# Attention/MoE block kernel: MoE tiles packed into six batches, softmax-max work packed into the first 12 units and its transpose moved into the unit loop, output combines respread

A Trainium2 kernel in raw Bass, reviewed for correctness before it was run.

## The reference

~~~python
import numpy as np
import jax
import jax.numpy as jnp
def _softmax(x, axis=-1):
    return jax.nn.softmax(x, axis=axis)
def _gelu(x):
    return jax.nn.gelu(x, approximate=True)
def _silu(x):
    return jax.nn.silu(x)
def _sigmoid(x):
    return jax.nn.sigmoid(x)
def _layernorm(x, axis=-1, eps=1e-05):
    m = jnp.mean(x, axis=axis, keepdims=True)
    v = jnp.var(x, axis=axis, keepdims=True)
    return (x - m) / jnp.sqrt(v + eps)
def _scatter_add(tgt, idx, src, axis=0):
    return tgt.at[idx].add(src)
def _segment_sum(src, seg, n):
    return jax.ops.segment_sum(src, seg, n)
kernel_name = 'mk_prb_d1_jaxref_r8_47442a'
def setup_inputs(seed: int=0):
    np.random.seed(seed)
    _w = jnp.asarray
    def _L0_attn_setup():
        import jax, jax.numpy as jnp
        import numpy as np
        B, N, D_MODEL, H = (4, 256, 128, 16)
        key = jax.random.key(seed)
        k1, k2, k3 = jax.random.split(key, 3)
        x = jax.random.normal(k1, (B, N, D_MODEL), dtype=jnp.float32)
        Wqkv = jax.random.normal(k2, (3 * D_MODEL, D_MODEL), dtype=jnp.float32) * 0.02
        bqkv = jnp.zeros((3 * D_MODEL,), dtype=jnp.float32)
        Wo = jax.random.normal(k3, (D_MODEL, D_MODEL), dtype=jnp.float32) * 0.02
        bo = jnp.zeros((D_MODEL,), dtype=jnp.float32)
        return {'x': x, 'Wqkv': Wqkv, 'bqkv': bqkv, 'Wo': Wo, 'bo': bo}
    _L0_attn_in = _L0_attn_setup()
    def _L0_ffn_setup():
        import jax, jax.numpy as jnp
        import numpy as np
        B, S, E, H, NE, TOP_K = (4, 256, 128, 256, 8, 2)
        key = jax.random.key(seed)
        ks = jax.random.split(key, 5)
        s = 0.02
        return {'x': jax.random.normal(ks[0], (B, S, E), jnp.float32), 'w1': jax.random.normal(ks[1], (NE, E, H), jnp.float32) * s, 'b1': jnp.zeros((NE, H), jnp.float32), 'w2': jax.random.normal(ks[2], (NE, H, H), jnp.float32) * s, 'b2': jnp.zeros((NE, H), jnp.float32), 'w3': jax.random.normal(ks[3], (NE, H, E), jnp.float32) * s, 'b3': jnp.zeros((NE, E), jnp.float32), 'gate_w': jax.random.normal(ks[4], (E, NE), jnp.float32) * s, 'gate_b': jnp.zeros((NE,), jnp.float32)}
    _L0_ffn_in = _L0_ffn_setup()
    _d = {'L0_attn_x': _L0_attn_in['x'], 'L0_attn_Wqkv': _L0_attn_in['Wqkv'], 'L0_attn_bqkv': _L0_attn_in['bqkv'], 'L0_attn_Wo': _L0_attn_in['Wo'], 'L0_attn_bo': _L0_attn_in['bo'], 'L0_ffn_w1': _L0_ffn_in['w1'], 'L0_ffn_b1': _L0_ffn_in['b1'], 'L0_ffn_w2': _L0_ffn_in['w2'], 'L0_ffn_b2': _L0_ffn_in['b2'], 'L0_ffn_w3': _L0_ffn_in['w3'], 'L0_ffn_b3': _L0_ffn_in['b3'], 'L0_ffn_gate_w': _L0_ffn_in['gate_w'], 'L0_ffn_gate_b': _L0_ffn_in['gate_b']}
    _x0 = _d['L0_attn_x']
    _d['L0_attn_x'] = jax.random.normal(jax.random.fold_in(jax.random.key(seed), 1), (16, 512, 128), dtype=_x0.dtype)
    del _x0
    return _d
def reference(L0_attn_x, L0_attn_Wqkv, L0_attn_bqkv, L0_attn_Wo, L0_attn_bo, L0_ffn_w1, L0_ffn_b1, L0_ffn_w2, L0_ffn_b2, L0_ffn_w3, L0_ffn_b3, L0_ffn_gate_w, L0_ffn_gate_b):
    def _L0_attn_ref(x, Wqkv, bqkv, Wo, bo):
        import jax, jax.numpy as jnp
        import numpy as np
        B, N, D_MODEL, H = (4, 256, 128, 16)
        b, n, _ = x.shape
        qkv = x @ Wqkv.T + bqkv
        qkv = qkv.reshape(b, n, H, -1).transpose(0, 2, 1, 3)
        q, k, v = jnp.split(qkv, 3, axis=-1)
        scale = k.shape[-1] ** 0.5
        scores = jnp.einsum('bhqd,bhkd->bhqk', q, k) / scale
        attn = jax.nn.softmax(scores, axis=-1)
        out = jnp.einsum('bhqk,bhkd->bhqd', attn, v)
        out = out.transpose(0, 2, 1, 3).reshape(b, n, -1)
        return out @ Wo.T + bo
    def _L0_ffn_ref(x, w1, b1, w2, b2, w3, b3, gate_w, gate_b):
        import jax, jax.numpy as jnp
        import numpy as np
        B, S, E, H, NE, TOP_K = (4, 256, 128, 256, 8, 2)
        gate_weights = jax.nn.softmax(x @ gate_w + gate_b, axis=-1)
        topk_vals, topk_idx = jax.lax.top_k(gate_weights, TOP_K)
        h = jax.nn.gelu(jnp.einsum('bse,neh->bsnh', x, w1) + b1, approximate=False)
        h = jax.nn.gelu(jnp.einsum('bsnh,nhk->bsnk', h, w2) + b2, approximate=False)
        expert_out = jnp.einsum('bsnh,nhe->bsne', h, w3) + b3
        gathered = jnp.take_along_axis(expert_out, topk_idx[..., None], axis=2)
        return jnp.sum(topk_vals[..., None] * gathered, axis=2)
    x = L0_attn_x
    xn = _layernorm(x, axis=-1)
    x = x + _L0_attn_ref(xn, L0_attn_Wqkv, L0_attn_bqkv, L0_attn_Wo, L0_attn_bo) + _L0_ffn_ref(xn, L0_ffn_w1, L0_ffn_b1, L0_ffn_w2, L0_ffn_b2, L0_ffn_w3, L0_ffn_b3, L0_ffn_gate_w, L0_ffn_gate_b)
    return x
_drawn_inputs = setup_inputs
def setup_inputs(seed=0):
    import zlib
    import numpy as np
    out = dict(_drawn_inputs(seed))
    spreads = {'L0_attn_bqkv': (0.0, 0.357),
     'L0_attn_bo': (0.0, 0.1),
     'L0_ffn_b1': (0.0, 0.8),
     'L0_ffn_b2': (0.0, 0.8),
     'L0_ffn_b3': (0.0, 0.334),
     'L0_ffn_gate_b': (0.0, 0.474)}
    factors = {'L0_attn_Wqkv': 8.0,
     'L0_ffn_w1': 8.0,
     'L0_ffn_w2': 8.0,
     'L0_ffn_w3': 8.0,
     'L0_ffn_gate_w': 2.89}
    for name, (base, spread) in spreads.items():
        noise = np.random.default_rng([zlib.crc32(name.encode()), seed]).standard_normal(out[name].shape)
        drawn = base * np.exp(spread * noise) if base else spread * noise
        out[name] = jnp.asarray(drawn.astype(out[name].dtype))
    for name, factor in factors.items():
        out[name] = (out[name] * factor).astype(out[name].dtype)
    return out
~~~

## The kernel before

This version passed the check below.

Parts that the change does not touch are left out, as marked.

~~~python
import concourse.bass as bass
from concourse import mybir
from contextlib import ExitStack
F32, BF16, I32, U32 = mybir.dt.float32, mybir.dt.bfloat16, mybir.dt.int32, mybir.dt.uint32
ALU, ACT, AX = mybir.AluOpType, mybir.ActivationFunctionType, mybir.AxisListType
P = 128
HEADS, HD = 16, 8
NB, SEQ, D = 16, 512, 128
CH = SEQ // P
TILES = NB * CH
NE, HID = 8, 256
SPLITS = 3
STACK = SPLITS * SPLITS * HD
SROWS = STACK + SPLITS
QUAD = 4
UNITS = HEADS // QUAD * CH
VW = 9 * HEADS + 24
SLOT = 256
ETILES = 72
WCOLS = HID + 2 * HID + 2 * D + D + 4
W2AT, W3AT, B3AT, BIAT = HID, 3 * HID, 3 * HID + 2 * D, 3 * HID + 3 * D
MOE0, MOE1, PER = 4, 12, 9
assert (MOE1 - MOE0) * PER == ETILES and ETILES * SLOT >= 2 * NB * SEQ + NE * (SLOT - 1)
EPS = 1e-5
SCALE = 1.0 / float(HD) ** 0.5
def build_block_kernel(nc, x, wq, wk, wv, wo, bq, bk, bv, bo, gate_w, gate_b, wall, ident, tri, iota, prio, out):
    with ExitStack() as ctx:
        def sb(name, shape, dt=F32):
            return ctx.enter_context(nc.sbuf_tensor(name, shape, dt))
        def sem(name):
            return ctx.enter_context(nc.semaphore(name))
        xn = sb("xn", [P, TILES, D])
        wq_s, wk_s, wv_s, wo_s = (sb(n, [P, P]) for n in ("wq_s", "wk_s", "wv_s", "wo_s"))
        bq_s, bk_s = sb("bq_s", [P, 1]), sb("bk_s", [P, 1])
# ... lines 35 to 48 left out
        v_s = [sb(f"v_s{i}", [P, CH, VW]) for i in range(2)]
        probs = sb("probs", [P, CH, QUAD, SEQ])
        mx, mr = sb("mx", [P, CH, HEADS]), sb("mr", [P, CH, HEADS])
        mparts = sb("mparts", [P, CH, SPLITS * HEADS], BF16)
        mT = sb("mT", [SPLITS * HEADS, SEQ], BF16)
        ot = sb("ot", [P, HEADS // QUAD, SEQ])
        rden, att = sb("rden", [P, CH, HEADS]), sb("att", [P, CH, D])
        attT, xres = sb("attT", [P, SEQ]), sb("xres", [P, CH, D])
# ... lines 57 to 69 left out
        wide = [w_e[i][:, k * SEQ:(k + 1) * SEQ] for i in range(3) for k in range(2)] + [flat(h2)]
        zeros = flat(h1)
        pair_b = flat(xs[0]).bitcast(BF16)
        tri_b, ones_b = flat(xs[1])[:, 0:64].bitcast(BF16), flat(xs[1])[:, 64:128].bitcast(BF16)
        tri_f = flat(xs[2])[:, 0:P]
        gathered = [w_e[i][:, 0:2 * CH * D].rearrange("p (k d) -> p k d", d=D) for i in range(2)]
        outbuf = [w_e[2][:, i * CH * D:(i + 1) * CH * D].rearrange("p (c d) -> p c d", d=D) for i in range(2)]
        psS = ctx.enter_context(nc.psum_tensor("psS", [P, 4, 512], F32))
        psM = ctx.enter_context(nc.psum_tensor("psM", [P, 2, 512], F32))
        psV = ctx.enter_context(nc.psum_tensor("psV", [P, 512], F32))
        psX = ctx.enter_context(nc.psum_tensor("psX", [P, 512], F32))
        first_banks = [psM[:, 0, :], psM[:, 1, :], psX[:, :], psS[:, 3, :]]
        psMT = psV[:, 0:256].bitcast(BF16)
        stack_d = nc.dram_tensor("stack_rows", [2, 2, HEADS, STACK, SEQ], BF16, kind="Internal").ap()
        max_d = nc.dram_tensor("max_rows", [2, SPLITS * HEADS, SEQ], BF16, kind="Internal").ap()
        xs_d = nc.dram_tensor("slot_rows", [ETILES * SLOT, D], F32, kind="Internal").ap()
        ys_d = nc.dram_tensor("slot_outs", [ETILES * SLOT, D], F32, kind="Internal").ap()
        xs_v = xs_d.rearrange("(n p c) d -> n p (c d)", p=P, c=2)
        ys_v = ys_d.rearrange("(n p c) d -> n p (c d)", p=P, c=2)
        x_v = x.rearrange("b (p c) d -> b p (c d)", c=CH)
        out_v = out.rearrange("b (p c) d -> b p (c d)", c=CH)
        LN_GROUPS = 4
        s_const, s_zero, s_cst, s_zset = sem("s_const"), sem("s_zero"), sem("s_cst"), sem("s_zset")
        s_ones = sem("s_ones")
        ROWS = 16 * 2 * SPLITS
        CLEAR = 8 * P
        CONSTANTS = 16 * 14
# ... lines 97 to 107 left out
        s_part, s_rows = sem("s_part"), sem("s_rows")
        s_stack = [[sem(f"s_stack{i}{q}") for q in range(HEADS // QUAD)] for i in range(2)]
        s_vp, s_v = sem("s_vp"), sem("s_v")
        s_mxmm, s_mx, s_mp = sem("s_mxmm"), sem("s_mx"), sem("s_mp")
        s_mt, s_mT, s_mw, s_mrow = sem("s_mt"), sem("s_mT"), sem("s_mw"), sem("s_mrow")
        s_st, s_exp, s_pvu, s_ot = sem("s_st"), sem("s_exp"), sem("s_pvu"), sem("s_ot")
        s_outt, s_rd, s_norm = sem("s_outt"), sem("s_rd"), sem("s_norm")
        s_att, s_attT, s_wo = sem("s_att"), sem("s_attT"), sem("s_wo")
        s_xres, s_xb, s_res = sem("s_xres"), sem("s_xb"), sem("s_res")
        s_scat = sem("s_scat")
        s_w = [sem(f"s_w{i}") for i in range(3)]
        s_xs = [sem(f"s_xs{i}") for i in range(3)]
        s_yst = [sem(f"s_yst{i}") for i in range(3)]
        s_xt, s_xT, s_h1m, s_h1 = sem("s_xt"), sem("s_xT"), sem("s_h1m"), sem("s_h1")
        s_h2m, s_h2, s_ym, s_y = sem("s_h2m"), sem("s_h2"), sem("s_ym"), sem("s_y")
        s_gath = [sem(f"s_gath{i}") for i in range(2)]
        s_out = [sem(f"s_out{i}") for i in range(2)]
        AHEAD = 1
        s_half, s_comb = sem("s_half"), sem("s_comb")
        s_settled = sem("s_settled")
        AUX = ["pv_last", "xq_turn", "xv_turn", "max_turn", "q_proj", "v_proj", "k_proj",
               "out0", "out1", "out2", "out3", "att_turn", "wo"]
        def between(b, moe):
            aux = [(a, None) for a in AUX]
            if isinstance(b, int) and b + 3 >= NB:
                aux = [a for a in aux if a[0] not in ("xq_turn", "q_proj", "k_proj")]
            if isinstance(b, int) and b + 1 >= NB:
                aux = [a for a in aux if a[0] not in ("xv_turn", "max_turn", "v_proj")]
            if not moe:
                return aux
            steps = [aux.pop(0), ("slot_turn", 0), aux.pop(0), ("slot_turn", 1), ("up", 0), aux.pop(0), aux.pop(0)]
            for t in range(PER):
                steps.append(("mid", t))
                if t + 1 < PER:
                    steps.append(("up", t + 1))
                if t + 2 < PER:
                    steps.append(("slot_turn", t + 2))
                steps += [aux.pop(0)] if aux else []
                steps.append(("down", t))
            return steps + aux
        def settle(eng):
            eng.sem_inc(s_settled, 1)
        def has_qk(b):
            return not isinstance(b, int) or b + 3 < NB
        def has_next(b):
            return not isinstance(b, int) or b + 1 < NB
        COMBINED = {12: range(0, 5), 13: range(5, 10), 14: range(10, 14), 15: range(14, 15)}
        def combined(b):
            return COMBINED.get(b, range(0)) if isinstance(b, int) else range(0)
        def batches(eng, body, loop_first=True):
            if loop_first:
                with eng.Fori(0, MOE0 // 2) as i:
                    for par in range(2):
                        body(2 * i + par, i, par, False)
            else:
                for b in range(MOE0):
                    body(b, b // 2, b % 2, False)
            with eng.Fori(MOE0 // 2, MOE1 // 2) as i:
                for par in range(2):
                    body(2 * i + par, i, par, True)
            for b in range(MOE1, NB):
                body(b, b // 2, b % 2, False)
        block = ctx.enter_context(nc.Block())
        @block.sync
        def _(sp):
# ... lines 173 to 182 left out
            for b in range(4, NB, 2):
                sp.dma_start(xn[:, CH * b:CH * (b + 2), :].rearrange("p (b c) d -> p b (c d)", c=CH),
                             x_v[b:b + 2].rearrange("b p k -> p b k")).then_inc(s_x[b // 4], 16)
            def clear(first, last):
                for r in range(first * CLEAR, last * CLEAR, CLEAR):
                    sp.dma_start(xs_d[r:r + CLEAR, :].rearrange("(p r) d -> p (r d)", p=P)
                                 .rearrange("p (i k) -> p i k", i=2),
                                 zeros[:, None, :].to_broadcast([P, 2, SEQ])).then_inc(s_zero, 16)
            def write_rows(g, pair, par, parts=parts):
                sp.wait_ge(s_part, 8 * (g + 1))
                settle(sp)
                if not isinstance(g, int) or g >= 2:
                    for q in range(HEADS // QUAD):
                        sp.wait_ge(s_stack[par][q], 32 * pair)
                for i in range(SPLITS):
                    for side in range(2):
# ... lines 199 to 203 left out
            def read_rows(par, q):
                for side, stack in ((0, qstack), (1, kstack)):
                    sp.dma_start(stack[par][0:STACK, QUAD * q:QUAD * (q + 1), :],
                                 stack_d[side, par, QUAD * q:QUAD * (q + 1)].rearrange("h r t -> r h t")).then_inc(s_stack[par][q], 16)
            def write_max(g, par):
                sp.wait_ge(s_mT, g + 1)
                sp.dma_start(max_d[par], mT[:, :]).then_inc(s_mw, 16)
            def read_max(g, par):
                sp.wait_ge(s_mw, 16 * (g + 1))
                sp.dma_start(qstack[par][STACK:SROWS, :, :],
# ... lines 214 to 224 left out
            for g in range(3):
                write_rows(g, g // 2, g % 2, first_parts[g])
                if g < 2:
                    sp.wait_ge(s_rows, ROWS * (g + 1))
                    sp.wait_ge(s_ones, 2 * (g + 1))
                    for q in range(HEADS // QUAD):
                        read_rows(g, q)
                clear((6, 8, 10)[g], (8, 10, 18)[g])
            write_max(0, 0)
            read_max(0, 0)
            def body(b, i, par, moe):
                late = list(combined(b))
                if has_qk(b):
                    if not moe:
                        sp.wait_ge(s_xn, LN_GROUPS)
                    sp.wait_ge(s_xqt, b + 3)
                    sp.dma_start(xq_rows[:, :, :], xn[:, bass.ds(CH * (b + 3), CH), :]).then_inc(s_xqrow, 16)
                if has_next(b):
                    sp.wait_ge(s_xvt, b + 1)
                    sp.dma_start(xv_rows[:, :, :], xn[:, bass.ds(CH * (b + 1), CH), :]).then_inc(s_xvrow, 16)
                sp.wait_ge(s_res, AHEAD + b)
                sp.dma_start(xres[:, :, :].rearrange("p c d -> p (c d)"),
                             x_v[bass.ds(b, 1)].rearrange("b p k -> (b p) k")).then_inc(s_xres, 16)
                if moe:
                    sp.wait_ge(s_scat, 2 * 16 * TILES)
                    sp.wait_ge(s_y, AHEAD + PER * (b - MOE0))
                    settle(sp)
                    for t in range(3):
                        n = PER * (b - MOE0) + t
                        load_rows(n, t)
                        load_weights(expert_of(n), t)
                if not isinstance(b, int) or b + 2 < NB:
                    sp.wait_ge(s_rows, ROWS * (b + 3))
                    for q in range(HEADS // QUAD):
                        sp.wait_ge(s_st, 2 * UNITS * b + 2 * CH * (q + 1))
                        read_rows(par, q)
                        if late:
                            store_out(late.pop(0))
                for g in late:
                    store_out(g)
                if has_next(b):
                    write_max(b + 1, 1 - par)
                    if not moe:
                        read_max(b + 1, 1 - par)
                for t in range(PER if moe else 0):
                    n = PER * (b - MOE0) + t
                    if t + 3 < PER:
                        sp.wait_ge(s_xt, n + 1)
                        load_rows(n + 3, t)
                        settle(sp)
                        e = expert_of(n + 3)
                    sp.wait_ge(s_y, AHEAD + n + 1)
                    if t + 3 < PER:
                        load_weights(e, t)
                    sp.dma_start(ys_v[bass.ds(n, 1)].rearrange("n p k -> (n p) k"),
                                 ys[t % 3][:, :, :].rearrange("p c d -> p (c d)")).then_inc(s_yst[t % 3], 16)
                    if t == 0:
                        read_max(b + 1, 1 - par)
                if has_qk(b):
                    write_rows(b + 3, i + (par + 3) // 2, 1 - par)
            def store_out(g):
                sp.wait_ge(s_comb, g + 1)
                sp.dma_start(out_v[g], outbuf[g % 2].rearrange("p c d -> p (c d)")).then_inc(s_out[g % 2], 16)
            batches(sp, body)
            store_out(NB - 1)
            for i in range(2):
                sp.wait_ge(s_out[i], 16 * NB // 2)
        @block.gpsimd
        def _(pool):
            def split(g, qk_f=qk_f, parts=parts, first=False):
                if not first:
                    pool.wait_ge(s_rows, ROWS * g)
                for side, s_f in ((0, s_qf), (1, s_kf)):
# ... lines 298 to 310 left out
            def scatter(g):
                for t in range(CH * g, CH * (g + 1)):
                    for k in range(2):
                        pool.indirect_dma_start(
                            out=xs_d, out_offset=bass.IndirectOffsetOnAxis(ap=slots[:, k, t:t + 1], axis=0),
                            in_=xn[:, t, :], in_offset=None).then_inc(s_scat, 16)
            def gather(g):
                if g >= 2:
# ... lines 319 to 332 left out
            for g in range(3):
                split(g, first_f[g], first_parts[g], True)
                if g == 0:
# ... lines 336 to 338 left out
                    pool.wait_ge(s_ones, 4)
            def body(b, i, par, moe):
                if isinstance(b, int) and b < MOE0:
                    if b == 0:
# ... lines 343 to 345 left out
                    else:
                        pool.wait_ge(s_res, AHEAD + b)
                    for g in range(4 * b, 4 * b + 4):
                        scatter(g)
                for g in combined(b):
                    if g == 0:
                        for i in range(3):
                            pool.wait_ge(s_yst[i], 16 * AHEAD + 16 * ETILES // 3)
                    gather(g)
                pool.wait_ge(s_xres, 16 * (b + 1))
# ... lines 356 to 363 left out
        def _(act):
            def deviation(i):
                act.wait_ge(s_var, i + 1)
                t0, t1 = TILES // LN_GROUPS * i, TILES // LN_GROUPS * (i + 1)
                act.activation(small[:, 3, t0:t1], small[:, 2, t0:t1], ACT.Sqrt).then_inc(s_sd, 1)
            def step(kind, t, b):
                if kind == "pv_last":
                    act.wait_ge(s_pvu, UNITS * (b + 1))
                    act.activation(ot[:, 3, :], psV[:, :], ACT.Copy).then_inc(s_ot, 1)
                elif kind == "xq_turn":
                    act.wait_ge(s_xqt, b + 4)
                    act.activation(xqT[:, :], psX[:, :], ACT.Copy).then_inc(s_xq, 1)
                elif kind == "q_proj":
                    act.wait_ge(s_qp, b + 4)
                    act.wait_ge(s_part, 8 * (b + 3))
                    act.activation(qk_f[:, 0, :], psM[:, 1, :], ACT.Identity, bias=bq_s[:, 0:1]).then_inc(s_qf, 1)
                elif kind == "k_proj":
                    act.wait_ge(s_kp, b + 4)
                    act.activation(qk_f[:, 1, :], psX[:, :], ACT.Identity, bias=bk_s[:, 0:1]).then_inc(s_kf, 1)
                elif kind == "att_turn":
                    act.wait_ge(s_att, b + 1)
# ... lines 385 to 395 left out
            for g in range(3):
# ... lines 397 to 402 left out
                act.wait_ge(s_kp, g + 1)
                act.activation(first_f[g][:, 1, :], psX[:, :], ACT.Identity, bias=bk_s[:, 0:1]).then_inc(s_kf, 1)
            for g in range(NB):
                if g % 4 == 0 and g // 4 + 1 < LN_GROUPS:
                    deviation(g // 4 + 1)
                act.wait_ge(s_gxt, g + 1)
# ... lines 409 to 414 left out
            act.wait_ge(s_rows, 3 * ROWS)
            def body(b, i, par, moe):
                for u in range(UNITS):
                    for half in range(2):
                        act.wait_ge(s_st, 2 * UNITS * b + 2 * u + half + 1)
                        if u >= CH and half == 0:
                            act.wait_ge(s_pvu, UNITS * b + u - CH + 1)
                        act.activation(probs[:, u % CH, 2 * half:2 * half + 2, :],
                                       psS[:, 2 * half:2 * half + 2, :], ACT.Exp, scale=SCALE).then_inc(s_exp, 1)
                    if u % CH == 0 and u:
                        q = u // CH - 1
                        act.wait_ge(s_pvu, UNITS * b + CH * (q + 1))
                        act.activation(ot[:, q, :], psV[:, :], ACT.Copy).then_inc(s_ot, 1)
                for kind, t in between(b, moe):
                    step(kind, t, b)
            batches(act, body)
        @block.tensor
        def _(pe):
            def turn_rows(dst, rows, done):
                for c in range(CH):
                    mm = pe.transpose(dst[:, c * P:(c + 1) * P], rows[:, c, :], ident_s[:, :])
                mm.then_inc(done, 1)
            def max_unit(g, pair, par, h, chunks):
                if h % QUAD == 0 and chunks[0] == 0:
                    pe.wait_ge(s_stack[par][h // QUAD], 32 * (pair + 1))
                for c in chunks:
                    i = CH * h + c
                    if i >= 2:
                        pe.wait_ge(s_mx, 4 * HEADS * g + i - 1)
                    pe.matmul(psM[:, i % 2, :], qstack[par][0:STACK, h, c * P:(c + 1) * P],
                              kstack[par][0:STACK, h, :], start=True, stop=True).then_inc(s_mxmm, 1)
            def pv_unit(b, par, u):
                q, kc = u // CH, u % CH
                pe.wait_ge(s_exp, 2 * UNITS * b + 2 * u + 2)
                if kc == 0 and q:
                    pe.wait_ge(s_ot, 4 * b + q)
                if u == 0:
                    pe.wait_ge(s_v, b + 1)
                for j in range(QUAD):
                    h = QUAD * q + j
                    mm = pe.matmul(psV[32 * j:32 * (j + 1), :], v_s[par][:, kc, 9 * h:9 * h + 32],
                                   probs[:, u % CH, j, :], start=(kc == 0), stop=(kc == CH - 1),
                                   tile_position=(0, 32 * j))
                mm.then_inc(s_pvu, 1)
                return mm
            def step(kind, t, b, par):
                if kind == "pv_last":
                    pv_unit(b, par, UNITS - 1)
                elif kind == "xq_turn":
                    pe.wait_ge(s_xqrow, 16 * (b + 1))
                    turn_rows(psX, xq_rows, s_xqt)
                elif kind == "xv_turn":
                    pe.wait_ge(s_xvrow, 16 * (b + 1))
                    pe.wait_ge(s_mx, 4 * HEADS * (b + 2))
                    turn_rows(psM[:, 0, :], xv_rows, s_xvt)
                elif kind == "max_turn":
                    pe.wait_ge(s_mp, 4 * (b + 2))
                    if not (isinstance(b, int) and b < 0):
                        pe.wait_ge(s_ot, 4 * b + 4)
                    settle(pe)
                    for c in range(CH):
                        mm = pe.transpose(psMT[0:SPLITS * HEADS, c * P:(c + 1) * P], mparts[:, c, :], ident_b[:, :])
                    mm.then_inc(s_mt, 1)
                elif kind == "q_proj":
                    pe.wait_ge(s_xq, b + 4)
                    pe.matmul(psM[:, 1, :], wq_s[:, :], xqT[:, :], start=True, stop=True).then_inc(s_qp, 1)
                elif kind == "k_proj":
                    pe.matmul(psX[:, :], wk_s[:, :], xqT[:, :], start=True, stop=True).then_inc(s_kp, 1)
                elif kind == "v_proj":
                    pe.wait_ge(s_xv, b + 2)
                    for c in range(CH):
                        mm = pe.matmul(psM[:, 0, c * P:(c + 1) * P], xvT[:, c * P:(c + 1) * P], wv_s[:, :],
                                       start=True, stop=True)
                    mm.then_inc(s_vp, 1)
                elif kind in ("out0", "out1", "out2", "out3"):
                    c = int(kind[3])
                    if c == 0:
                        pe.wait_ge(s_ot, 4 * b + 4)
                        if has_next(b):
                            pe.wait_ge(s_mT, b + 2)
                    elif c == 1 and has_qk(b):
                        pe.wait_ge(s_qf, b + 4)
                    elif c == 1 and has_next(b):
                        pe.wait_ge(s_mx, 4 * HEADS * (b + 2))
                    elif c == 2 and has_next(b):
                        pe.wait_ge(s_v, b + 2)
                    elif c == 2:
                        pe.wait_ge(s_res, AHEAD + b)
                    elif c == 3 and has_qk(b):
                        pe.wait_ge(s_kf, b + 4)
                    dst = (psV[:, :], psM[:, 1, :], psM[:, 0, :], psX[:, :])[c]
                    for q in range(HEADS // QUAD):
                        mm = pe.transpose(dst[:, q * P:(q + 1) * P], ot[:, q, c * P:(c + 1) * P], ident_s[:, :])
                    mm.then_inc(s_outt, 1)
                elif kind == "att_turn":
                    pe.wait_ge(s_norm, CH * (b + 1))
                    turn_rows(psM[:, 1, :], att, s_att)
                elif kind == "wo":
                    pe.wait_ge(s_attT, b + 1)
                    for c in range(CH):
                        mm = pe.matmul(psM[:, 0, c * P:(c + 1) * P], attT[:, c * P:(c + 1) * P], wo_s[:, :],
                                       start=True, stop=True)
                    mm.then_inc(s_wo, 1)
                else:
                    n, w = PER * (b - MOE0) + t, w_e[t % 3]
                    third = 16 * (PER // 3 * (b - MOE0) + t // 3 + 1)
                    if kind == "slot_turn":
                        pe.wait_ge(s_xs[t % 3], third)
                        if t:
# ... lines 524 to 526 left out
                        mm.then_inc(s_xt, 1)
                    elif kind == "up":
                        pe.wait_ge(s_w[t % 3], third)
                        pe.wait_ge(s_xT, n + 1)
# ... lines 531 to 535 left out
                        mm.then_inc(s_h1m, 1)
                    elif kind == "mid":
                        pe.wait_ge(s_h1, 2 * n + 2)
                        if t:
# ... lines 540 to 546 left out
                    elif kind == "down":
                        pe.wait_ge(s_h2, 2 * n + 2)
                        if t:
                            pe.wait_ge(s_y, AHEAD + n)
                        for c in range(2):
                            for k in range(2):
# ... lines 553 to 562 left out
            for g in range(3):
# ... lines 564 to 567 left out
                if g:
                    pe.wait_ge(s_kf, g)
                pe.matmul(psX[:, :], wk_s[:, :], xqT[:, :], start=True, stop=True).then_inc(s_kp, 1)
                if g == 0:
                    for c in range(CH):
# ... lines 573 to 575 left out
            def gate(g):
# ... lines 577 to 582 left out
                if g:
                    pe.wait_ge(s_gx, g)
                    for c in range(CH):
                        at = NE * (CH * (g - 1) + c)
                        mm = pe.matmul(psV[:, at:at + NE], gate_xT[(g - 1) % 2][:, c * P:(c + 1) * P], gw_s[:, :],
                                       start=True, stop=True)
                    mm.then_inc(s_logit, 1)
# ... lines 590 to 595 left out
            for h in range(HEADS):
                if h % 2 and before + h // 2 <= NB:
                    gate(before + h // 2)
                if h % QUAD == 0:
                    pe.wait_ge(s_stack[0][h // QUAD], 32)
                for c in range(CH):
                    if h:
# ... lines 603 to 605 left out
            pe.wait_ge(s_lread, 1)
            step("max_turn", None, -1, 1)
            pe.wait_ge(s_pick, 1)
            pe.wait_ge(s_mx, 4 * HEADS)
            for i, m in enumerate((tri_b, ones_b)):
                mm = pe.matmul(psM[:, i, :], m, pair_b, start=True, stop=True)
            mm.then_inc(s_rank, 1)
            pe.wait_ge(s_ranked, 1)
            pe.wait_ge(s_mT, 1)
            def body(b, i, par, moe):
                if moe:
                    pe.wait_ge(s_y, AHEAD + PER * (b - MOE0))
                elif isinstance(b, int):
                    pe.wait_ge(s_y, AHEAD + ETILES)
                pe.wait_ge(s_res, AHEAD + b)
                pe.wait_ge(s_mrow, 16 * (b + 1))
                for u in range(UNITS):
                    q, kc = u // CH, u % CH
                    for half in range(2):
                        if u:
                            pe.wait_ge(s_exp, 2 * UNITS * b + 2 * u + half - 1)
                        for j in range(2 * half, 2 * half + 2):
                            h = QUAD * q + j
                            mm = pe.matmul(psS[:, j, :], kstack[par][0:SROWS, h, kc * P:(kc + 1) * P],
                                           qstack[par][0:SROWS, h, :], start=True, stop=True)
                        mm.then_inc(s_st, 1)
                    if has_next(b):
                        max_unit(b + 1, i + (par + 1) // 2, 1 - par, u, range(0, 2))
                    if u:
                        mm = pv_unit(b, par, u - 1)
                    if has_next(b):
                        max_unit(b + 1, i + (par + 1) // 2, 1 - par, u, range(2, CH))
                for kind, t in between(b, moe):
                    step(kind, t, b, par)
            batches(pe, body)
        @block.vector
        def _(dve):
            done = [0]
            def link(ins):
                done[0] += 1
                ins.then_inc(s_dve, 1)
                dve.wait_ge(s_dve, done[0])
            dve.sem_inc(s_res, AHEAD)
            dve.sem_inc(s_y, AHEAD)
            for place in s_yst:
                dve.sem_inc(place, 16 * AHEAD)
            dve.sem_inc(s_xv, AHEAD)
            dve.wait_ge(s_const, CONSTANTS)
            dve.tensor_copy(ident_b[:, :], ident_s[:, :])
            dve.tensor_copy(tri_b, tri_f)
            dve.memset(ones_b, 1.0).then_inc(s_cst, 1)
            def layer_norm(i):
# ... lines 658 to 666 left out
                link(dve.tensor_tensor(mean, st[:, :, 1], st[:, :, 4], ALU.add))
                dve.tensor_scalar(mean, mean, 0.5, None, ALU.mult)
                link(dve.tensor_tensor(sq, sq, sq, ALU.mult))
                link(dve.tensor_scalar(sq, sq, 0.25, EPS, ALU.mult, ALU.add))
# ... lines 671 to 677 left out
                ins.then_inc(s_xn, 1)
            def max_unit(g, h, banks=(psM[:, 0, :], psM[:, 1, :]) * 2):
                for c in range(CH):
                    dve.wait_ge(s_mxmm, 4 * HEADS * g + CH * h + c + 1)
                    dve.reduce_max(mx[:, c, h:h + 1], banks[c], AX.X).then_inc(s_mx, 1)
            def split_max(g):
                part = [mparts[:, :, HEADS * i:HEADS * (i + 1)] for i in range(SPLITS)]
                dve.wait_ge(s_mx, 4 * HEADS * (g + 1))
                dve.tensor_scalar(part[0], mx[:, :, :], -1.0, None, ALU.mult).then_inc(s_mp, 1)
                dve.wait_ge(s_mp, 4 * g + 1)
                dve.scalar_tensor_tensor(out=mr[:, :, :], in0=mx[:, :, :], scalar=-1.0, in1=part[0], op0=ALU.mult,
# ... lines 689 to 692 left out
                dve.tensor_tensor(part[2], mr[:, :, :], part[1], ALU.subtract).then_inc(s_mp, 1)
            def step(kind, t, b, par):
                if kind == "xv_turn":
                    dve.wait_ge(s_xvt, b + 2)
                    dve.tensor_copy(xvT[:, :], psM[:, 0, :]).then_inc(s_xv, 1)
                elif kind == "max_turn":
                    dve.wait_ge(s_mt, b + 2)
                    if not (isinstance(b, int) and b < 0):
                        dve.wait_ge(s_mw, 16 * (b + 1))
                    dve.tensor_copy(mT[:, :], psMT[0:SPLITS * HEADS, :]).then_inc(s_mT, 1)
                elif kind == "v_proj":
                    dve.wait_ge(s_vp, b + 2)
# ... lines 705 to 708 left out
                elif kind in ("out0", "out1", "out2", "out3"):
# ... lines 710 to 714 left out
                    dve.tensor_tensor(att[:, c, :].rearrange("p (h e) -> p h e", e=HD), src[:, :, 0:HD],
                                      rden[:, c, :, None].to_broadcast([P, HEADS, HD]), ALU.mult).then_inc(s_norm, 1)
                elif kind == "wo":
                    dve.wait_ge(s_wo, b + 1)
# ... lines 719 to 721 left out
                    dve.tensor_tensor(xn[:, bass.ds(CH * b, CH), :], psM[:, 0, :].rearrange("p (c d) -> p c d", d=D),
                                      xres[:, :, :], ALU.add).then_inc(s_res, 1)
                elif kind == "slot_turn":
                    n = PER * (b - MOE0) + t
                    dve.wait_ge(s_xt, n + 1)
                    dve.tensor_copy(xT[t % 2][:, :], psS[:, 2, 0:SLOT]).then_inc(s_xT, 1)
                elif kind == "down":
                    n = PER * (b - MOE0) + t
                    dve.wait_ge(s_ym, n + 1)
                    dve.wait_ge(s_yst[t % 3], 16 * AHEAD + 16 * (PER // 3 * (b - MOE0) + t // 3))
                    w = w_e[t % 3][:, B3AT:B3AT + D]
                    dve.tensor_tensor(ys[t % 3][:, :, :], psS[:, 3, 0:2 * D].rearrange("p (c d) -> p c d", d=D),
                                      w[:, None, :].to_broadcast([P, 2, D]), ALU.add).then_inc(s_y, 1)
            def scattered(b):
                if is_moe[0]:
# ... lines 737 to 740 left out
            def route():
# ... lines 742 to 798 left out
                for t0 in range(0, ETILES, TILES):
                    t1 = min(ETILES, t0 + TILES)
                    c = wide[1][:, 0:(t1 - t0) * NE].rearrange("p (t e) -> p t e", e=NE)
                    link(dve.tensor_tensor(c, iota_s[:, t0:t1, None].to_broadcast([P, t1 - t0, NE]),
                                           end[:, None, :].to_broadcast([P, t1 - t0, NE]), ALU.is_ge))
                    link(dve.tensor_reduce(col[6][:, 0:t1 - t0], c, AX.X, ALU.add))
                    ins = dve.tensor_scalar(etile[:, t0:t1], col[6][:, 0:t1 - t0], float(NE - 1), None, ALU.min)
                    if t1 < ETILES:
                        link(ins)
                ins.then_inc(s_slots, 1)
            def combine(g):
                if g >= 2:
                    dve.wait_ge(s_out[g % 2], 16 * (g // 2))
                dve.wait_ge(s_gath[g % 2], 16 * 2 * CH * (g // 2 + 1))
                dve.wait_ge(s_res, AHEAD + g + 1)
                for k, gate in enumerate((gate1, gate2)):
                    for c in range(CH):
# ... lines 816 to 824 left out
            dve.wait_ge(s_ones, 1)
            step("v_proj", None, -1, 1)
            for i in range(1, LN_GROUPS):
                layer_norm(i)
            for h in range(HEADS):
                max_unit(0, h, first_banks)
            dve.wait_ge(s_logit, NB)
            dve.tensor_tensor(wide[0].rearrange("p (t e) -> p t e", e=NE), psV[:, :].rearrange("p (t e) -> p t e", e=NE),
                              gb_s[:, None, :].to_broadcast([P, TILES, NE]), ALU.add).then_inc(s_lread, 1)
            split_max(0)
            step("max_turn", None, -1, 1)
            dve.wait_ge(s_ones, 4)
            route()
            def body(b, i, par, moe):
                is_moe[0] = moe
                late = list(combined(b))
                for u in range(UNITS):
                    if has_next(b):
                        max_unit(b + 1, u)
                    if u % 3 == 0 and u and late:
                        combine(late.pop(0))
                if has_next(b):
                    split_max(b + 1)
                for kind, t in between(b, moe):
                    step(kind, t, b, par)
            batches(dve, body)
            combine(NB - 1)
def kernel(**inputs):
    import numpy as np
    import concourse.bacc as bacc
    from concourse.bass_utils import run_bass_kernel_spmd
    get = lambda n: np.asarray(inputs[n])
    x = np.ascontiguousarray(get("L0_attn_x"))
    rows = get("L0_attn_Wqkv").reshape(HEADS, 3, HD, D)
    bias = get("L0_attn_bqkv").reshape(HEADS, 3, HD)
    w1, w2, w3 = get("L0_ffn_w1"), get("L0_ffn_w2"), get("L0_ffn_w3")
    b1, b2, b3 = get("L0_ffn_b1"), get("L0_ffn_b2"), get("L0_ffn_b3")
    wall = np.concatenate([
        w1,
        w2.reshape(NE, 2, P, HID).transpose(0, 2, 1, 3).reshape(NE, P, 2 * HID),
        w3.reshape(NE, 2, P, D).transpose(0, 2, 1, 3).reshape(NE, P, 2 * D),
        np.broadcast_to(b3[:, None, :], (NE, P, D)),
        b1.reshape(NE, 2, P).transpose(0, 2, 1),
        b2.reshape(NE, 2, P).transpose(0, 2, 1)], axis=2)
# ... lines 869 to 879 left out
    args = [nc.dram_tensor(f"in_{n}", a.shape, F32, kind="ExternalInput").ap() for n, a in arrays.items()]
    out = nc.dram_tensor("out", x.shape, F32, kind="ExternalOutput").ap()
# ... lines 882 to 885 left out
~~~

## The change

The 72 expert tiles now run in batches 4 to 9, twelve per batch, so the final gather and combine work spreads over the six remaining batches. The next batch's score maxima are issued over the first 12 of 16 units, and their transpose runs inside the unit loop. That transpose goes into the `psX` bank, because `psV` is still accumulating at that point. The max rows are therefore written and read back earlier, and the next batch's first score matmuls no longer wait for the previous residual add.

~~~diff
--- before.py
+++ after.py
@@ -18,9 +18,9 @@
 SLOT = 256
 ETILES = 72
 WCOLS = HID + 2 * HID + 2 * D + D + 4
 W2AT, W3AT, B3AT, BIAT = HID, 3 * HID, 3 * HID + 2 * D, 3 * HID + 3 * D
-MOE0, MOE1, PER = 4, 12, 9
+MOE0, MOE1, PER = 4, 10, 12
 assert (MOE1 - MOE0) * PER == ETILES and ETILES * SLOT >= 2 * NB * SEQ + NE * (SLOT - 1)
 EPS = 1e-5
 SCALE = 1.0 / float(HD) ** 0.5
 def build_block_kernel(nc, x, wq, wk, wv, wo, bq, bk, bv, bo, gate_w, gate_b, wall, ident, tri, iota, prio, out):
@@ -78,9 +78,9 @@
         psM = ctx.enter_context(nc.psum_tensor("psM", [P, 2, 512], F32))
         psV = ctx.enter_context(nc.psum_tensor("psV", [P, 512], F32))
         psX = ctx.enter_context(nc.psum_tensor("psX", [P, 512], F32))
         first_banks = [psM[:, 0, :], psM[:, 1, :], psX[:, :], psS[:, 3, :]]
-        psMT = psV[:, 0:256].bitcast(BF16)
+        psMT = psX[:, 0:256].bitcast(BF16)
         stack_d = nc.dram_tensor("stack_rows", [2, 2, HEADS, STACK, SEQ], BF16, kind="Internal").ap()
         max_d = nc.dram_tensor("max_rows", [2, SPLITS * HEADS, SEQ], BF16, kind="Internal").ap()
         xs_d = nc.dram_tensor("slot_rows", [ETILES * SLOT, D], F32, kind="Internal").ap()
         ys_d = nc.dram_tensor("slot_outs", [ETILES * SLOT, D], F32, kind="Internal").ap()
@@ -124,19 +124,20 @@
         s_out = [sem(f"s_out{i}") for i in range(2)]
         AHEAD = 1
         s_half, s_comb = sem("s_half"), sem("s_comb")
         s_settled = sem("s_settled")
-        AUX = ["pv_last", "xq_turn", "xv_turn", "max_turn", "q_proj", "v_proj", "k_proj",
+        MAX_UNITS = 12
+        AUX = ["pv_last", "xq_turn", "xv_turn", "q_proj", "v_proj", "k_proj",
                "out0", "out1", "out2", "out3", "att_turn", "wo"]
         def between(b, moe):
             aux = [(a, None) for a in AUX]
             if isinstance(b, int) and b + 3 >= NB:
                 aux = [a for a in aux if a[0] not in ("xq_turn", "q_proj", "k_proj")]
             if isinstance(b, int) and b + 1 >= NB:
-                aux = [a for a in aux if a[0] not in ("xv_turn", "max_turn", "v_proj")]
+                aux = [a for a in aux if a[0] not in ("xv_turn", "v_proj")]
             if not moe:
                 return aux
-            steps = [aux.pop(0), ("slot_turn", 0), aux.pop(0), ("slot_turn", 1), ("up", 0), aux.pop(0), aux.pop(0)]
+            steps = [aux.pop(0), ("slot_turn", 0), aux.pop(0), ("slot_turn", 1), ("up", 0), aux.pop(0)]
             for t in range(PER):
                 steps.append(("mid", t))
                 if t + 1 < PER:
                     steps.append(("up", t + 1))
@@ -150,9 +151,10 @@
         def has_qk(b):
             return not isinstance(b, int) or b + 3 < NB
         def has_next(b):
             return not isinstance(b, int) or b + 1 < NB
-        COMBINED = {12: range(0, 5), 13: range(5, 10), 14: range(10, 14), 15: range(14, 15)}
+        COMBINED = {10: range(0, 3), 11: range(3, 6), 12: range(6, 8), 13: range(8, 10), 14: range(10, 12),
+                    15: range(12, 15)}
         def combined(b):
             return COMBINED.get(b, range(0)) if isinstance(b, int) else range(0)
         def batches(eng, body, loop_first=True):
             if loop_first:
@@ -255,18 +257,20 @@
                         load_weights(expert_of(n), t)
                 if not isinstance(b, int) or b + 2 < NB:
                     sp.wait_ge(s_rows, ROWS * (b + 3))
                     for q in range(HEADS // QUAD):
+                        if q == HEADS // QUAD - 1 and has_next(b):
+                            write_max(b + 1, 1 - par)
+                            read_max(b + 1, 1 - par)
                         sp.wait_ge(s_st, 2 * UNITS * b + 2 * CH * (q + 1))
                         read_rows(par, q)
-                        if late:
+                        if q == 2 and late:
                             store_out(late.pop(0))
+                elif has_next(b):
+                    write_max(b + 1, 1 - par)
+                    read_max(b + 1, 1 - par)
                 for g in late:
                     store_out(g)
-                if has_next(b):
-                    write_max(b + 1, 1 - par)
-                    if not moe:
-                        read_max(b + 1, 1 - par)
                 for t in range(PER if moe else 0):
                     n = PER * (b - MOE0) + t
                     if t + 3 < PER:
                         sp.wait_ge(s_xt, n + 1)
@@ -277,10 +281,8 @@
                     if t + 3 < PER:
                         load_weights(e, t)
                     sp.dma_start(ys_v[bass.ds(n, 1)].rearrange("n p k -> (n p) k"),
                                  ys[t % 3][:, :, :].rearrange("p c d -> p (c d)")).then_inc(s_yst[t % 3], 16)
-                    if t == 0:
-                        read_max(b + 1, 1 - par)
                 if has_qk(b):
                     write_rows(b + 3, i + (par + 3) // 2, 1 - par)
             def store_out(g):
                 sp.wait_ge(s_comb, g + 1)
@@ -433,13 +435,13 @@
             def turn_rows(dst, rows, done):
                 for c in range(CH):
                     mm = pe.transpose(dst[:, c * P:(c + 1) * P], rows[:, c, :], ident_s[:, :])
                 mm.then_inc(done, 1)
-            def max_unit(g, pair, par, h, chunks):
-                if h % QUAD == 0 and chunks[0] == 0:
-                    pe.wait_ge(s_stack[par][h // QUAD], 32 * (pair + 1))
-                for c in chunks:
-                    i = CH * h + c
+            def max_tiles(g, pair, par, first, last):
+                for i in range(first, last):
+                    h, c = i // CH, i % CH
+                    if i % (QUAD * CH) == 0:
+                        pe.wait_ge(s_stack[par][h // QUAD], 32 * (pair + 1))
                     if i >= 2:
                         pe.wait_ge(s_mx, 4 * HEADS * g + i - 1)
                     pe.matmul(psM[:, i % 2, :], qstack[par][0:STACK, h, c * P:(c + 1) * P],
                               kstack[par][0:STACK, h, :], start=True, stop=True).then_inc(s_mxmm, 1)
@@ -461,17 +463,16 @@
                 if kind == "pv_last":
                     pv_unit(b, par, UNITS - 1)
                 elif kind == "xq_turn":
                     pe.wait_ge(s_xqrow, 16 * (b + 1))
+                    pe.wait_ge(s_mT, b + 2)
                     turn_rows(psX, xq_rows, s_xqt)
                 elif kind == "xv_turn":
                     pe.wait_ge(s_xvrow, 16 * (b + 1))
                     pe.wait_ge(s_mx, 4 * HEADS * (b + 2))
                     turn_rows(psM[:, 0, :], xv_rows, s_xvt)
                 elif kind == "max_turn":
                     pe.wait_ge(s_mp, 4 * (b + 2))
-                    if not (isinstance(b, int) and b < 0):
-                        pe.wait_ge(s_ot, 4 * b + 4)
                     settle(pe)
                     for c in range(CH):
                         mm = pe.transpose(psMT[0:SPLITS * HEADS, c * P:(c + 1) * P], mparts[:, c, :], ident_b[:, :])
                     mm.then_inc(s_mt, 1)
@@ -489,10 +490,8 @@
                 elif kind in ("out0", "out1", "out2", "out3"):
                     c = int(kind[3])
                     if c == 0:
                         pe.wait_ge(s_ot, 4 * b + 4)
-                        if has_next(b):
-                            pe.wait_ge(s_mT, b + 2)
                     elif c == 1 and has_qk(b):
                         pe.wait_ge(s_qf, b + 4)
                     elif c == 1 and has_next(b):
                         pe.wait_ge(s_mx, 4 * HEADS * (b + 2))
@@ -501,8 +500,10 @@
                     elif c == 2:
                         pe.wait_ge(s_res, AHEAD + b)
                     elif c == 3 and has_qk(b):
                         pe.wait_ge(s_kf, b + 4)
+                    elif c == 3 and has_next(b):
+                        pe.wait_ge(s_mT, b + 2)
                     dst = (psV[:, :], psM[:, 1, :], psM[:, 0, :], psX[:, :])[c]
                     for q in range(HEADS // QUAD):
                         mm = pe.transpose(dst[:, q * P:(q + 1) * P], ot[:, q, c * P:(c + 1) * P], ident_s[:, :])
                     mm.then_inc(s_outt, 1)
@@ -616,10 +617,10 @@
                 if moe:
                     pe.wait_ge(s_y, AHEAD + PER * (b - MOE0))
                 elif isinstance(b, int):
                     pe.wait_ge(s_y, AHEAD + ETILES)
-                pe.wait_ge(s_res, AHEAD + b)
                 pe.wait_ge(s_mrow, 16 * (b + 1))
+                tiles = [min(4 * HEADS, 4 * HEADS * u // MAX_UNITS) for u in range(UNITS + 1)]
                 for u in range(UNITS):
                     q, kc = u // CH, u % CH
                     for half in range(2):
                         if u:
@@ -628,14 +629,19 @@
                             h = QUAD * q + j
                             mm = pe.matmul(psS[:, j, :], kstack[par][0:SROWS, h, kc * P:(kc + 1) * P],
                                            qstack[par][0:SROWS, h, :], start=True, stop=True)
                         mm.then_inc(s_st, 1)
+                    if u == 0:
+                        pe.wait_ge(s_res, AHEAD + b)
+                    middle = (tiles[u] + tiles[u + 1]) // 2
                     if has_next(b):
-                        max_unit(b + 1, i + (par + 1) // 2, 1 - par, u, range(0, 2))
+                        max_tiles(b + 1, i + (par + 1) // 2, 1 - par, tiles[u], middle)
                     if u:
-                        mm = pv_unit(b, par, u - 1)
+                        pv_unit(b, par, u - 1)
                     if has_next(b):
-                        max_unit(b + 1, i + (par + 1) // 2, 1 - par, u, range(2, CH))
+                        max_tiles(b + 1, i + (par + 1) // 2, 1 - par, middle, tiles[u + 1])
+                        if u == UNITS - 2:
+                            step("max_turn", None, b, par)
                 for kind, t in between(b, moe):
                     step(kind, t, b, par)
             batches(pe, body)
         @block.vector
@@ -840,12 +846,15 @@
                 late = list(combined(b))
                 for u in range(UNITS):
                     if has_next(b):
                         max_unit(b + 1, u)
-                    if u % 3 == 0 and u and late:
+                    if u == UNITS // 2 and late:
                         combine(late.pop(0))
                 if has_next(b):
                     split_max(b + 1)
+                    step("max_turn", None, b, par)
+                for g in late:
+                    combine(g)
                 for kind, t in between(b, moe):
                     step(kind, t, b, par)
             batches(dve, body)
             combine(NB - 1)
~~~

## The check

The check is the build for the chip, then a run in the instruction-level simulator with its race detector on. The run must end, and the outputs must be finite and agree with the reference within bounds. The ways it can end:

A. it passes
B. a data race: two accesses to the same memory (SBUF, PSUM or DRAM) that nothing orders, a PSUM bank conflict among them
C. a semaphore race: a wait that different increments can meet, or an increment or clear that is not ordered with a wait and can change what the wait sees
D. deadlock or hang: instructions wait on each other for ever, whether the build finds the cycle, the simulator stops, or the run times out
E. NaN or inf turns up in an output or on the way
F. wrong values: finite, but they differ from the reference by more than the check allows
G. a read of memory that was never written or still holds another tile's data, or an access out of bounds
H. the build refuses the kernel: no space, an operand or instruction that the hardware rules do not allow, or a check of the builder such as low-precision accumulation
I. the chip stops the program with an error

## The review, before the run

**`psX`, which now also holds `psMT` (most changed).**
- Before the new write at `u == UNITS - 2`, the last user of `psX` is `out3` of the previous batch, read by the vector engine. The tensor engine waited for that read in `att_turn`, at `s_norm, CH * (b + 1)`.
- The scalar engine's `k_proj` read is older still, and `out3` waits on `s_kf`.
- After the write, the next writer is `xq_turn`, which gained `pe.wait_ge(s_mT, b + 2)`.
- Batches 13 and 14 have no `xq_turn`. There `out3` takes the new `elif c == 3 and has_next(b)` wait. Batch 15 has no max transpose.
- In the prologue, `s_mp >= 4` implies all 64 `reduce_max` reads, including those of `psX` through `first_banks`. `pe.wait_ge(s_mT, 1)` precedes the loop.

**`psV`.** The transpose no longer touches it, so dropping the `s_ot` wait in `max_turn` and the `s_mT` wait in `out0` is sound. The PV group open over units 12 to 15 is in another bank, so its written-bits are not cleared. `s_lread` still guards the logits.

**The later `s_res` wait.**
- Only the score matmuls of unit 0 now precede it, and they write `psS`.
- The exp reads of the previous batch were awaited in `pv_last`. Expert use of `psS` is closed by the `s_y` waits, with `AHEAD + ETILES` = 73 after the loop.
- `psM`, which `wo` still holds, is first written by `max_tiles`, after the wait. The `att_turn` read of `psM[:, 1, :]` was closed by `s_attT`.

**Max tiles.**
- `tiles` is 0, 5, 10, 16, 21, 26, 32, 37, 42, 48, 53, 58, 64, then 64. All 64 tiles are issued once, before unit 14.
- Every index goes through the loop, so the `s_stack` waits at 0, 16, 32 and 48 all occur.
- Bank `i % 2` matches the vector engine's `banks[c]`, and the `s_mx` wait keeps two tiles in flight.

**Max rows.**
- `write_max(b + 1)` needs `s_mT >= b + 2`. That needs only max tiles whose stacks were loaded in body b-1, so holding back `read_rows(par, 3)` makes no cycle.
- `read_max` overwrites `qstack[1 - par][STACK:SROWS]`. Its last readers were the scores of body b-1, already past.
- `mT` is protected by `s_mw, 16 * (b + 1)`. The `elif` covers batch 14.

**Expert counts.**
- 6 × 12 = 72, and `PER // 3` = 4 keeps place `t % 3` aligned across bodies.
- `s_yst` ends at 16 + 24·16 = 400, which equals `16 * AHEAD + 16 * ETILES // 3`.
- `between` places the nine remaining aux steps at t = 0 to 8 and leaves none over.

**Combines.**
- `COMBINED` covers 0 to 14 once, and 15 follows the loop.
- Batch 10: `combine(0)` runs at unit 8, then `store_out(0)` at q = 2. After the max transpose come `combine(1)` and `combine(2)`, the latter needing `s_out[0] >= 16`, already issued.
- Batch 11: `combine(5)` needs stores 1 and 3, and store 3 goes at q = 2.
- Batch 14: sync waits for `s_mT` before store 10, but `combine(11)` needs only store 9.
- Batch 15: `combine(14)` needs store 12, issued as soon as `combine(12)` is done.
- Pool's gathers precede its `s_xres` work. A gather that waits for the combine two groups earlier is always served by an earlier step.
- `w_e` is reused only after all `s_yst` counts.

**Batches 10 and 11 as static bodies.** They take the same path that batches 12 to 15 took before.

**Numerics.** Arithmetic and dtypes are unchanged.

**Least trusted.** The combine/gather/store ring deserves least trust, since part of `gather` and `combine` is not shown. Next is the larger unrolled loop body, with 24 tiles per trip instead of 18 and more register-valued waits.

Chances: A 86%, B 4%, C 2%, D 4%, E 0.5%, F 1%, G 0.5%, H 1.5%, I 0.5%.

Forecast: A.

## The result

The version passed the check.

## An earlier try

An earlier version of this change deadlocked:

~~~text
DeadlockException: Deadlock detected!
simulate(): machine quiescent with 41 timeline(s) still parked — deadlock:
  core 0 I-10553: parked on SemWait { wait: SyncWait { sync_type: semaphore, id: 185, ant_name: Some("s_out0"), wait_mode: sem_ge_imm, wait_value: Some(96), wait_reg: None }, receive_overhead_ns: 11 }
  core 0 I-1095: parked on SemWait { wait: SyncWait { sync_type: semaphore, id: 149, ant_name: Some("s_mT"), wait_mode: sem_ge_imm, wait_value: Some(16), wait_reg: None }, receive_overhead_ns: 0 }
  core 0 I-2178: parked on SemWait { wait: SyncWait { sync_type: semaphore, id: 188, ant_name: Some("s_comb"), wait_mode: sem_ge_imm, wait_value: Some(13), wait_reg: None }, receive_overhead_ns: 8 }
  core 0 I-3473: parked on SemWait { wait: SyncWait { sync_type: semaphore, id: 154, ant_name: Some("s_pvu"), wait_mode: sem_ge_imm, wait_value: Some(232), wait_reg: None }, receive_overhead_ns: 8 }
  core 0 I-3475: parked on DeviceAcquire { device: Engine { engine: Activation, component: WAIT_STAGE }, role: OTHER, parts: DeviceParts { mask: 65535, mode: 0 } }
[cut]
~~~

From that version to this one:

~~~diff
--- before.py
+++ after.py
@@ -13,19 +13,19 @@
 STACK = SPLITS * SPLITS * HD
 SROWS = STACK + SPLITS
 QUAD = 4
 UNITS = HEADS // QUAD * CH
 VW = 9 * HEADS + 24
 SLOT = 256
 ETILES = 72
 WCOLS = HID + 2 * HID + 2 * D + D + 4
 W2AT, W3AT, B3AT, BIAT = HID, 3 * HID, 3 * HID + 2 * D, 3 * HID + 3 * D
-MOE0, MOE1, PER = 4, 12, 9
+MOE0, MOE1, PER = 4, 10, 12
 assert (MOE1 - MOE0) * PER == ETILES and ETILES * SLOT >= 2 * NB * SEQ + NE * (SLOT - 1)
 EPS = 1e-5
 SCALE = 1.0 / float(HD) ** 0.5
 def build_block_kernel(nc, x, wq, wk, wv, wo, bq, bk, bv, bo, gate_w, gate_b, wall, ident, tri, iota, prio, out):
     with ExitStack() as ctx:
         def sb(name, shape, dt=F32):
             return ctx.enter_context(nc.sbuf_tensor(name, shape, dt))
         def sem(name):
             return ctx.enter_context(nc.semaphore(name))
@@ -146,19 +146,20 @@
                 steps += [aux.pop(0)] if aux else []
                 steps.append(("down", t))
             return steps + aux
         def settle(eng):
             eng.sem_inc(s_settled, 1)
         def has_qk(b):
             return not isinstance(b, int) or b + 3 < NB
         def has_next(b):
             return not isinstance(b, int) or b + 1 < NB
-        COMBINED = {12: range(0, 5), 13: range(5, 10), 14: range(10, 14), 15: range(14, 15)}
+        COMBINED = {10: range(0, 3), 11: range(3, 6), 12: range(6, 8), 13: range(8, 10), 14: range(10, 12),
+                    15: range(12, 15)}
         def combined(b):
             return COMBINED.get(b, range(0)) if isinstance(b, int) else range(0)
         def batches(eng, body, loop_first=True):
             if loop_first:
                 with eng.Fori(0, MOE0 // 2) as i:
                     for par in range(2):
                         body(2 * i + par, i, par, False)
             else:
                 for b in range(MOE0):
@@ -256,19 +257,19 @@
                         load_weights(expert_of(n), t)
                 if not isinstance(b, int) or b + 2 < NB:
                     sp.wait_ge(s_rows, ROWS * (b + 3))
                     for q in range(HEADS // QUAD):
                         if q == HEADS // QUAD - 1 and has_next(b):
                             write_max(b + 1, 1 - par)
                             read_max(b + 1, 1 - par)
                         sp.wait_ge(s_st, 2 * UNITS * b + 2 * CH * (q + 1))
                         read_rows(par, q)
-                        if late:
+                        if q == 2 and late:
                             store_out(late.pop(0))
                 elif has_next(b):
                     write_max(b + 1, 1 - par)
                     read_max(b + 1, 1 - par)
                 for g in late:
                     store_out(g)
                 for t in range(PER if moe else 0):
                     n = PER * (b - MOE0) + t
                     if t + 3 < PER:
@@ -840,23 +841,25 @@
             step("max_turn", None, -1, 1)
             dve.wait_ge(s_ones, 4)
             route()
             def body(b, i, par, moe):
                 is_moe[0] = moe
                 late = list(combined(b))
                 for u in range(UNITS):
                     if has_next(b):
                         max_unit(b + 1, u)
-                    if u % 3 == 0 and u and late:
+                    if u == UNITS // 2 and late:
                         combine(late.pop(0))
                 if has_next(b):
                     split_max(b + 1)
                     step("max_turn", None, b, par)
+                for g in late:
+                    combine(g)
                 for kind, t in between(b, moe):
                     step(kind, t, b, par)
             batches(dve, body)
             combine(NB - 1)
 def kernel(**inputs):
     import numpy as np
     import concourse.bacc as bacc
     from concourse.bass_utils import run_bass_kernel_spmd
     get = lambda n: np.asarray(inputs[n])
~~~

## Which parts matter

Each of these was run through the same check:

- the change without its part at lines 465 to 473 (from `turn_rows(psX, xq_rows, s_xqt)`) of the kernel before: deadlocked ("DeadlockException: Deadlock detected! / simulate(): machine quiescent with 5 timeline(s) still parked — deadlock: /   core 0 I-10262: parked on SemWait { wait: SyncWait { sync_type: semaphore, id: 148, ant_name: Some("s_mt"), wait_mode: sem_ge_reg, wait_value: None, wait_reg: Some("DVE_tmp_10240") }, receive_overhead_ns: 11 }")

## Why

The earlier deadlock decides the riskiest place, the output ring.

**The earlier deadlock.**
- The vector engine parks on `s_out0` with value 96. In `combine(g)` the wait `16 * (g // 2)` gives 96 on the even place only for g = 12.
- In that version batch 14 had combines 10 to 13 at units 3, 6, 9 and 12, so `combine(12)` stood at unit 9, ahead of `split_max` and `step("max_turn", None, b, par)`.
- The 96 needs the store of group 10. Sync reaches that store in batch 14 only after the `elif has_next(b)` branch, whose `write_max(15)` waits for `s_mT` 16. That is the second parked line.
- The vector engine raises `s_mT` to 16 in the max_turn that follows unit 9. So sync waits for the vector engine, and the vector engine waits for a store behind sync's wait.
- `s_pvu` 232 fits. With 40 maxima read, tile 42 of unit 8 is blocked ahead of the PV matmul of unit 7, which is number 224 + 8.

**Why the ring now closes.**
- Batch 14 holds groups 10 and 11. They need stores 8 and 9, both issued in batch 13.
- Only the first combine of a batch, at `u == UNITS // 2`, precedes max_turn. Its predecessor's store is always in an earlier batch: 3 needs 1, 6 needs 4, 8 needs 6, 10 needs 8, 12 needs 10.
- `combine(2)` and `combine(5)` need stores 0 and 3, which sync issues at `if q == 2 and late:`, before `write_max`.
- `combine(14)` needs store 12, and batch 15 has no max rows to wait for.

By the code, either the new `COMBINED` or the later combines alone would break that cycle. Neither was run alone.

**The dropped `s_ot` wait.**
- The run without lines 465 to 473 kept `pe.wait_ge(s_ot, 4 * b + 4)` in max_turn, which the tensor engine now reaches at `u == UNITS - 2`.
- The fourth `s_ot` increment is the scalar engine's pv_last copy. It waits for `s_pvu, UNITS * (b + 1)`, and the tensor engine issues that last PV unit after max_turn. It would wait for its own later work.
- The vector engine's parked `s_mt` wait agrees. Its value is in a register, so the report does not name the trip; by the code the first loop trip already blocks.

So deleting the wait was required. It was safe because the transpose moved from `psV` to `psX`. In `psV` it would have overwritten the PV sums still open over units 12 to 15 (not run).

**The `psX` handover.**
- The vector engine reads the transpose when it copies `psMT` to `mT`.
- The next writer is xq_turn, held by `pe.wait_ge(s_mT, b + 2)`.
- In batches 13 and 14 xq_turn is absent, and out3 takes `elif c == 3 and has_next(b):`.
- Without the xq_turn wait, nothing visible orders that write after the vector read, so a race would be expected. The part-left-out run also lacked this wait but hung first, so it does not test it. The out3 wait was not tested alone either.

**The later `s_res` wait.** Before it come only unit 0's scores into `psS`. The exps of the previous batch were awaited in pv_last and the expert reads by the `s_y` waits. `psM`, which the residual add reads, is first written by `max_tiles`, after the wait. Placing the wait below that call would let tile 0 write `psM[:, 0, :]` under the residual read (not run).

**Counts.** 6 × 12 = 72 tiles. Twelve is a multiple of three, so `t % 3` and `PER // 3` stay aligned, and each `s_yst` reaches 16 + 16·24 = 400, the value the pool engine waits for before `gather(0)`. `tiles` issues 64 tiles by unit 11.

The inner lines of `gather` and `combine` are partly left out, so their share rests on the passing run.

## On a chip

No run on a chip is shown. The Trainium skill's page "PSUM — Partial Sum Buffer" says two engines on one bank and quadrant at once raise an error rather than being arbitrated, so the new `psX` handover to `xq_turn` depends on the `s_mT` wait holding under the chip's own timing. The gain in speed is not shown by anything here.

## The review in hindsight

The forecast was right. The step that decided it is the walk through the combine ring with batch numbers: "Batch 14: sync waits for `s_mT` before store 10, but `combine(11)` needs only store 9." That is the place where the earlier try hung, when batch 14 also held `combine(12)`, which needs store 10. The review also named the combine/gather/store ring as deserving least trust, and the earlier try supports that choice.

On the dropped `s_ot` wait, the review calls the removal "sound". The run with that part left out shows more: at `u == UNITS - 2` the wait had to go, because its last increment depends on the PV unit issued later by the same engine. Reading where pv_last stands against the new call would have shown this. It does not weaken the verdict.

The statement on gathers ("waits for the combine two groups earlier") rests on lines that are left out, and the review said as much. The parked `s_comb` 13 in the earlier try would fit `gather(14)` under that reading.

## What to carry to other kernels

When work moves earlier in one engine's program, list every wait it carries along and check that no increment it needs comes from work the same engine issues later. When a wait is moved ahead of a store or load in an in-order queue, check for each batch, the last ones included, whether the producer of that wait first needs the store behind it. Count ring buffers by group number: with two places, group g needs the store of g − 2, and check that this store does not stand behind a wait whose increment the engine running the combine makes only after that combine.
